# A change to a kernel

A Trainium2 kernel in Tile for eight cores. Each change is traced through the code before it is run; then its result is given, and at the end why.

## The inputs

From the reference program:

~~~python
kernel_name = 'mk_seq_preln_d1_jaxref_r4_8b9ab8'
~~~

The reference program's inputs, by name, type and shape, before any split over the cores:

~~~text
L0_attn_x: bfloat16 [2, 1024, 512]
L0_attn_Wq: bfloat16 [512, 64]
L0_attn_Wk: bfloat16 [512, 64]
L0_attn_Wv: bfloat16 [512, 128]
L0_attn_Wo: bfloat16 [128, 512]
L0_attn_Wb: bfloat16 [512, 64]
L0_attn_bb: bfloat16 [64]
L0_attn_Wd: bfloat16 [512, 64]
L0_attn_bd: bfloat16 [64]
L0_ffn_w1: bfloat16 [1408, 512]
L0_ffn_w2: bfloat16 [1408, 512]
L0_ffn_w3: bfloat16 [512, 1408]
~~~

## The kernel

This version passes the check below.

~~~python
import numpy as np
import ml_dtypes
from concourse import mybir
import concourse.bass as bass
from concourse.libnrt import PhysicalAddress, get_dma_mask_from_physical, logical_to_physical_core_id
A = mybir.AluOpType
F = mybir.ActivationFunctionType
ET = mybir.EngineType
BF = mybir.dt.bfloat16
F32 = mybir.dt.float32
F16 = mybir.dt.float16
I16 = mybir.dt.int16
U16 = mybir.dt.uint16
ALL8 = ("core_a", "core_b", "hbm")
EPS_LN = 1e-5
EPS_Q = 1e-8
NW = 1408 * 512
LEV = [64, 32, 16, 8, 4]
NLEV = len(LEV)
NCOL = 9
def input_shard_spec():
    return {
        "L0_attn_x": ("core_a", ("core_b", "hbm"), None),
        "L0_ffn_w1": (ALL8, None),
        "L0_ffn_w2": (ALL8, None),
        "L0_ffn_w3": (ALL8, None),
    }
def _tables():
    C = 128
    r = np.arange(C)[:, None]
    t = np.arange(C)[None, :]
    M = np.zeros((C, NCOL + 1, C), np.float32)
    M[:, 0] = -1.0 * (r <= t)
    for i, b in enumerate(LEV):
        mid = t // (2 * b) * 2 * b + b
        M[:, 1 + i] = -1.0 * np.where(t < mid, (r > t) & (r < mid), (r >= mid) & (r <= t))
    for j in range(3):
        M[:, 6 + j] = -1.0 * ((r <= t) & (r > 4 * (t // 4) + j))
    M[:, 9] = -1.0 * (r > t)
    mask = np.zeros((C, 3, C), np.float32)
    s = np.arange(C)[:, None]
    mask[:, 0] = (s // 4 == t // 4) & (s <= t)
    for i, b in ((1, 4), (2, 8)):
        mask[:, i] = (s // (2 * b) == t // (2 * b)) & (s % (2 * b) < b) & (t % (2 * b) >= b)
    return M.reshape(C, -1), mask.reshape(C, -1)
def kernel(tc, ins, outs):
    nc = tc.nc
    out = outs[0]
    G8 = [list(range(8))]
    x = ins["L0_attn_x"]
    M_np, mask_np = _tables()
    mt_d = nc.inline_tensor(M_np.astype(np.float16), name="mt")
    mk_d = nc.inline_tensor(mask_np.astype(np.float16), name="mk")
    id_d = nc.inline_tensor(np.eye(128, dtype=np.float32).astype(ml_dtypes.bfloat16), name="ident")
    cm_np = np.zeros((8, 128, 5), np.float32)
    for c in range(8):
        m = [1.0 if j < c % 4 else 0.0 for j in range(3)]
        cm_np[c, :] = [1 - m[1], 1 - m[2], m[0], m[1], m[2]]
    cm_d = nc.inline_tensor(cm_np, name="coremask")
    v, s, pe, gp, sy = nc.vector, nc.scalar, nc.tensor, nc.gpsimd, nc.sync
    with tc.sbuf_pool(name="sb", bufs=1) as sb, tc.psum_pool(name="ps", bufs=1) as ps:
        def T(shape, dt, name):
            return sb.tile(shape, dt, name=name)
        def P(tag, shape=None, dt=F32, name=None):
            return ps.tile(shape or [128, 512], dt, name=name or tag, tag=tag)
        MP = [(0, 2), (2, 6), (6, 11)]
        KP = [(0, 6), (6, 11)]
        gall = T([128, 8, 4], F32, "gall")
        sall = T([128, 8, 130], BF, "sall")
        w12all = [T([128, 8, (b - a) * 128], BF, f"w12all{i}") for i, (a, b) in enumerate(MP)]
        w3all = [T([128, 8, (b - a) * 64], BF, f"w3all{i}") for i, (a, b) in enumerate(KP)]
        land = [T([128, 8, 512], BF, "land0"), T([128, 8, 256], BF, "land1"), T([128, 8, 256], BF, "land2")]
        shared = [gall, sall] + w12all + w3all + land
        with tc.collective(replica_groups=G8, shared_outs=[t[:] for t in shared], sems=13) as cc, \
                tc.manual_schedule(engines={ET.PE, ET.Activation, ET.DVE, ET.SP, ET.Pool}):
            sem = iter(cc.sems)
            def bcast(dst, src):
                h = next(sem)
                inc = cc.remote_dma_broadcast_einops(dst[:], src, remote_sem=h, repeat="R p f -> S p R f")
                cc.wait_inc(h, inc, acquire=[dst[:]])
            s.preload_act_table_set("natural_log_exp_and_others")
            x_sb = T([128, 2, 512], BF, "x_sb")
            W3 = T([128, 3, 4, 64], BF, "W3")
            Wv = T([128, 4, 128], BF, "Wv")
            Wq = T([128, 4, 64], BF, "Wq")
            stage = T([128, 4, 64], BF, "stage_wb")
            v4 = lambda nm: ins[nm][:, :].rearrange("(p a) k -> p a k", a=4)
            w12 = [T([88, 2, 512], BF, f"w{i}s") for i in (1, 2)]
            w3s = T([64, 1408], BF, "w3s")
            Mt = T([128, 1280], F16, "Mt")
            mk = T([128, 384], F16, "mk")
            wo = T([128, 512], BF, "wo")
            cm = T([128, 5], F32, "cm")
            ident = T([128, 128], BF, "ident_sb")
            bb = T([128, 128], BF, "bb")
            bdc = T([128, 1], BF, "bdc")
            sy.dma_start(out=x_sb[:, 0, :], in_=x[0, 0:128, :])
            sy.dma_start(out=x_sb[:, 1, :], in_=x[0, 128:256, :])
            sy.dma_start(out=stage[:], in_=v4("L0_attn_Wb"))
            sy.dma_start(out=W3[:, 1], in_=v4("L0_attn_Wd"))
            sy.dma_start(out=W3[:, 2], in_=v4("L0_attn_Wk"))
            sy.dma_start(out=w12[0][:], in_=ins["L0_ffn_w1"][:, :].rearrange("(j p) d -> p j d", j=2))
            sy.dma_start(out=Mt[:, 1152:1280], in_=mt_d[:, 1152:1280])
            sy.dma_start(out=Wv[:], in_=v4("L0_attn_Wv"))
            sy.dma_start(out=w12[1][:], in_=ins["L0_ffn_w2"][:, :].rearrange("(j p) d -> p j d", j=2))
            sy.dma_start(out=w3s[:], in_=ins["L0_ffn_w3"][:, :])
            sy.dma_start(out=Mt[:, 0:1152], in_=mt_d[:, 0:1152])
            sy.dma_start(out=Wq[:], in_=v4("L0_attn_Wq"))
            sy.dma_start(out=wo[:], in_=ins["L0_attn_Wo"][:, :])
            pid_sp = sy.partition_id()
            sy.dma_start(out=cm[:], in_=cm_d[bass.ds(pid_sp, 1), :, :].rearrange("o p f -> (o p) f"))
            gp.dma_start(out=ident[:], in_=id_d[:, :])
            for i, nm in enumerate(("L0_attn_bb", "L0_attn_bd")):
                gp.dma_start(out=bb[:, i * 64:(i + 1) * 64], in_=ins[nm][:].rearrange("(o k) -> o k", o=1).to_broadcast([128, 64]))
            ones = T([128, 128], BF, "ones")
            gp.memset(ones[:], 1.0)
            onesf = T([128, 128], F32, "onesf")
            gp.memset(onesf[:], 1.0)
            neg = T([128, 128], F16, "neg")
            gp.memset(neg[:], -1.0)
            for c in range(2):
                gp.dma_start(out=bdc[c * 64:(c + 1) * 64, :], in_=ins["L0_attn_bd"][:].rearrange("(k o) -> k o", o=1))
            kz = T([128, 516], BF, "kz")
            gp.memset(kz[:], 0.0)
            tl = T([128, 2], F32, "tl")
            gp.memset(tl[:], 1.0)
            dmy = T([128, 128], BF, "dmy")
            v.memset(dmy[:], 0.0)
            epst = T([128, 1], F32, "epst")
            v.memset(epst[:], EPS_LN)
            gpart = T([128, 4], F32, "gpart")
            v.memset(gpart[:], 0.0)
            s_send = T([128, 130], BF, "s_send")
            v.memset(s_send[:, 128:130], 0.0)
            pid_v = v.partition_id()
            base_v = (pid_v // 4) * 4
            s.activation(W3[:, 0], stage[:], F.Copy, scale=-1.0)
            def fill(dst, n):
                for _ in range(n):
                    pe.matmul(dst[:, 0:128], lhsT=dmy[:], rhs=dmy[:], start=True, stop=True)
            fill(P("b4", name="DM"), 35)
            def stats(src, tag):
                st = T([128, 6], F32, "st" + tag)
                v.bn_stats(st[:], src)
                mv = T([128, 2], F32, "mv" + tag)
                return lambda: (v.bn_aggr(mv[:], st[:]), mv)[1]
            rs, sd, dg, dr = {}, {}, {}, {}
            def rstd(c, mv):
                lv = T([128, 1], F32, f"lv{c}")
                s.activation(lv[:], mv[:, 1:2], F.Ln, bias=epst[:])
                rs[c], sd[c] = T([128, 1], F32, f"rs{c}"), T([128, 1], F32, f"sd{c}")
                dg[c], dr[c] = T([128, 128], BF, f"dg{c}"), T([128, 128], F32, f"dr{c}")
                s.activation(sd[c][:], lv[:], F.Exp, scale=0.5)
                s.activation(rs[c][:], lv[:], F.Exp, scale=-0.5)
                gp.tensor_scalar(out=dr[c][:], in0=ident[:], scalar1=rs[c][:], scalar2=None, op0=A.mult)
            def diag(c):
                v.tensor_scalar(out=dg[c][:], in0=ident[:], scalar1=sd[c][:], scalar2=None, op0=A.mult)
            xT = T([128, 4, 256], BF, "xT")
            xc = T([128, 2, 512], BF, "xc")
            tpx = [P("b3", [128, 4, 128], BF, "tpx0"), P("b7", [128, 4, 128], BF, "tpx1")]
            TM = [P(f"b{c}", name=f"TM{c}") for c in range(2)]
            KM = P("b4", name="KM")
            V = P("b2", name="V")
            def xpose(c):
                for a in range(4):
                    pe.transpose(tpx[c][:, a, :], xc[:, c, :].rearrange("p (d a) -> p a d", a=4)[:, a, :], ident[:])
            def proj(c):
                cs = slice(c * 128, (c + 1) * 128)
                for a in range(4):
                    pe.matmul(TM[c][:, 0:192], lhsT=xT[:, a, cs], rhs=W3[:, :, a, :], start=(a == 0), stop=False)
                pe.matmul(TM[c][:, 0:128], lhsT=dg[c][:], rhs=bb[:], start=False, stop=True)
            def projv(c):
                cs = slice(c * 128, (c + 1) * 128)
                for a in range(4):
                    pe.matmul(V[:, c * 128:(c + 1) * 128], lhsT=xT[:, a, cs], rhs=Wv[:, a, :], start=(a == 0), stop=(a == 3))
            def projk(c, g, w):
                cs = slice(c * 128, (c + 1) * 128)
                o = (KM if g else V)[c * 64:(c + 1) * 64, g * 128:(g + 1) * 128]
                for a in range(4):
                    pe.matmul(o, lhsT=w[:, a, :], rhs=xT[:, a, cs], start=(a == 0), stop=(a == 3))
            ab = T([88, 2, 1024], BF, "ab")
            ab3 = T([64, 1408], BF, "ab3")
            def absw(dst, src):
                v.tensor_scalar(out=dst.bitcast(U16), in0=src.bitcast(U16), scalar1=0x7FFF, scalar2=None, op0=A.bitwise_and)
            raw12 = T([128, 1408], BF, "raw12")
            tpw = {}
            def wpose(i, mm=(0, 11)):
                if i < 2:
                    tp = tpw[i] = P(f"b{5 + i}", [128, 4, 176], BF, f"tpw{i}")
                    for k in range(4):
                        for j in range(2):
                            pe.transpose(tp[:, k, j * 88:(j + 1) * 88], w12[i][:, j, k * 128:(k + 1) * 128], ident[0:88, 0:88])
                else:
                    if 2 not in tpw:
                        tpw[2] = P("b6", [128, 11, 64], BF, "tpw3")
                    tp = tpw[2]
                    for m in range(*mm):
                        pe.transpose(tp[:, m, :], w3s[:, m:1408:11], ident[0:64, 0:64])
            def wevac(i, p, f):
                a, b = MP[p]
                o = raw12[:, a * 128:b * 128].rearrange("p (q m w k) -> p w k q m", q=16, w=2, k=4)[:, i]
                f(o, tpw[i][:].rearrange("p k (q m) -> p k q m", m=11)[:, :, :, a:b])
            e = T([128, 2, 128], F32, "e")
            u = T([128, 2, 128], F32, "u")
            l = T([128, 2, 128], F32, "l")
            L = T([128, 2, 64], F16, "L")
            Lf = L[:].rearrange("p c k -> p (c k)")
            dtm = T([128, 2, 64], F32, "dtm")
            dk = T([128, 2, 64], F32, "dk")
            vsb = T([128, 2, 128], BF, "vsb")
            ek = T([128, 128], F32, "ek")
            uk = T([128, 128], F32, "uk")
            lk = T([128, 128], F32, "lk")
            zt = T([128, 2, 64], F32, "zt")
            rk = T([128, 128], F32, "rk")
            dt = T([128, 128], F32, "dt")
            nm = T([128, 1], F32, "nm")
            def sp_u(dst, src):
                v.tensor_scalar(out=dst, in0=src, scalar1=1e18, scalar2=1.0, op0=A.min, op1=A.add)
            def sp_L(c):
                v.tensor_tensor(out=L[:, c], in0=zt[:, c], in1=l[:, c, 0:64], op=A.max)
            def sp_d(c):
                v.scalar_tensor_tensor(out=dtm[:, c], in0=TM[c][:, 64:128], scalar=rs[c][:], in1=l[:, c, 64:128], op0=A.mult, op1=A.max)
            def sp_z(c):
                v.tensor_scalar(out=zt[:, c], in0=TM[c][:, 0:64], scalar1=rs[c][:], scalar2=6.0e4, op0=A.mult, op1=A.min)
            GP = None
            def magsum(i):
                src, n, k1 = (ab[:, i], 88, 8) if i < 2 else (ab3, 64, 11)
                for k in range(k1):
                    pe.matmul(GP[:, i:i + 1], lhsT=src[:, k * 128:(k + 1) * 128], rhs=ones[0:n, 0:1], start=(k == 0), stop=(k == k1 - 1))
            mv0 = stats(x_sb[:, 0], "a0")()
            v.tensor_scalar(out=nm[:], in0=mv0[:, 0:1], scalar1=-1.0, scalar2=None, op0=A.mult)
            s.activation(xc[:, 0], x_sb[:, 0], F.Identity, bias=nm[:])
            xpose(0)
            mv1 = stats(x_sb[:, 1], "a1")()
            v.tensor_scalar(out=xc[:, 1], in0=x_sb[:, 1], scalar1=mv1[:, 0:1], scalar2=None, op0=A.subtract)
            v.tensor_scalar(out=bb[:, 0:64], in0=bb[:, 0:64], scalar1=-1.0, scalar2=None, op0=A.mult)
            rstd(0, mv0)
            rstd(1, mv1)
            bdf = T([128, 1], F32, "bdf")
            gp.tensor_copy(bdf[:], bdc[:])
            gp.dma_start(out=mk[:], in_=mk_d[:, :])
            xpose(1)
            v.tensor_copy(xT[:, :, 0:128], tpx[0][:])
            diag(0)
            v.tensor_copy(xT[:, :, 128:256], tpx[1][:])
            diag(1)
            proj(0)
            proj(1)
            s.activation(e[:, 0], TM[0][:, 0:128], F.Exp, scale=rs[0][:])
            s.activation(e[:, 1], TM[1][:, 0:128], F.Exp, scale=rs[1][:])
            wpose(0)
            wevac(0, 0, s.copy)
            sp_z(0)
            sp_u(u[:, 0], e[:, 0])
            sp_u(u[:, 1], e[:, 1])
            sp_z(1)
            s.activation(l[:, 0], u[:, 0], F.Ln)
            s.activation(l[:, 1], u[:, 1], F.Ln)
            wevac(0, 1, s.copy)
            projv(0)
            projv(1)
            for c in range(2):
                pe.matmul(V[c * 64:(c + 1) * 64, 256:384], lhsT=onesf[:, 0:64], rhs=dr[c][:], start=True, stop=True)
            for c in range(2):
                projk(c, 2, W3[:, 1])
            s.copy(rk[:], V[:, 256:384])
            sp_L(0)
            sp_L(1)
            for c in range(2):
                s.activation(vsb[:, c], V[:, c * 128:(c + 1) * 128], F.Copy, scale=rs[c][:])
            wevac(0, 2, s.copy)
            GP = P("b3", name="GP")
            sp_d(0)
            sp_d(1)
            for c in range(2):
                v.scalar_tensor_tensor(out=dk[:, c], in0=TM[c][:, 128:192], scalar=rs[c][:], in1=dtm[:, c], op0=A.mult, op1=A.mult)
            v.tensor_tensor(out=dt[:], in0=KM[:, 256:384], in1=rk[:], op=A.mult)
            absw(ab[:, 0], w12[0][:].rearrange("p j d -> p (j d)"))
            s.activation(ek[:], dt[:], F.Exp, bias=bdf[:])
            sfx = Mt[:, 1152:1280]
            SU = P("b7", name="SU")
            pe.matmul(SU[:, 64:128], lhsT=sfx, rhs=L[:, 1, :], start=True, stop=True)
            pe.matmul(SU[:, 128:192], lhsT=sfx, rhs=L[:, 0, :], start=True, stop=True)
            pe.matmul(SU[:, 0:64], lhsT=sfx, rhs=L[:, 0, :], start=True, stop=False)
            pe.matmul(SU[:, 0:64], lhsT=neg[:], rhs=L[:, 1, :], start=False, stop=True)
            for h in range(2):
                hs = slice(h * 64, h * 64 + 64)
                pe.matmul(SU[hs, 192:193], lhsT=L[:, 0, :], rhs=neg[:, 0:1], start=True, stop=False)
                pe.matmul(SU[hs, 192:193], lhsT=L[:, 1, :], rhs=neg[:, 0:1], start=False, stop=True)
            pe.matmul(SU[64:128, 193:194], lhsT=L[:, 0, :], rhs=neg[:, 0:1], start=True, stop=True)
            wpose(1)
            absw(ab[:, 1], w12[1][:].rearrange("p j d -> p (j d)"))
            sp_u(uk[:], ek[:])
            absw(ab3[:], w3s[:])
            for i in range(3):
                magsum(i)
            v.tensor_copy(gpart[:, 0:3], GP[:, 0:3])
            bcast(gall, gpart[:])
            es = T([128, 192], F32, "es")
            s.activation(es[:], SU[:, 0:192], F.Exp)
            s.activation(s_send[:, 128:129], SU[:, 192:193], F.Exp)
            s.activation(tl[64:128, 0:1], SU[64:128, 193:194], F.Exp)
            s.activation(lk[:], uk[:], F.Ln)
            for p in range(3):
                wevac(1, p, s.copy)
            for c in range(2):
                projk(c, 1, W3[:, 2])
            DA = P("b5", name="DA")
            pe.matmul(DA[:], lhsT=Lf, rhs=Mt[:, 512:1024], start=True, stop=True)
            ks = T([128, 192], BF, "ks")
            v.tensor_tensor(out=ks[:, 0:128], in0=es[:, 0:128], in1=dk[:].rearrange("p c k -> p (c k)"), op=A.mult)
            v.tensor_tensor(out=ks[:, 128:192], in0=es[:, 128:192], in1=dk[:, 0], op=A.mult)
            dkm = T([128, 128], F32, "dkm")
            dkb = T([128, 128], BF, "dkb")
            v.scalar_tensor_tensor(out=dkm[:], in0=dt[:], scalar=bdf[:], in1=lk[:], op0=A.add, op1=A.max)
            v.tensor_tensor(out=dkm[:], in0=dkm[:], in1=rk[:], op=A.mult)
            E = T([128, NCOL, 128], BF, "E")
            Ef = E[:].rearrange("p n t -> p (n t)")
            s.activation(Ef[:, 512:1024], DA[:], F.Exp)
            wom = T([128, 1], F32, "wom")
            woj = T([128, 512], BF, "woj")
            woc = T([128, 512], BF, "woc")
            s.activation(woj[:], wo[:], F.Copy, scale=1.0 / 512, accum_out=wom[:])
            ST = P("b1", name="ST")
            for h in range(2):
                hs = slice(h * 64, h * 64 + 64)
                for c in range(2):
                    pe.matmul(ST[hs, 0:128], lhsT=ks[:, c * 64:(c + 1) * 64], rhs=vsb[:, c, :], start=(c == 0), stop=(c == 1))
            pe.matmul(ST[64:128, 128:256], lhsT=ks[:, 128:192], rhs=vsb[:, 0, :], start=True, stop=True)
            for c in range(2):
                projk(c, 0, Wq)
            GD = P("b7", name="GD")
            GA = GD[:, 0:32]
            pe.matmul(GA, lhsT=onesf[:], rhs=gall[:].rearrange("p r f -> p (r f)"), start=True, stop=True)
            pe.matmul(GD[:, 128:256], lhsT=Lf, rhs=Mt[:, 1024:1152], start=True, stop=True)
            DB = P("b0", name="DB")
            pe.matmul(DB[:], lhsT=Lf, rhs=Mt[:, 0:512], start=True, stop=True)
            qb = T([128, 128], BF, "qb")
            v.tensor_copy(s_send[:, 0:128], ST[:, 0:128])
            v.tensor_tensor(out=qb[:], in0=V[:, 0:128], in1=rk[:], op=A.mult)
            bcast(sall, s_send[:])
            v.tensor_tensor(out=dkb[:], in0=KM[:, 128:256], in1=dkm[:], op=A.mult)
            wpose(2)
            gam = T([128, 4], F32, "gam")
            inv = T([128, 4], F32, "inv")
            v.tensor_reduce(out=gam[:], in_=GA.rearrange("p (r f) -> p f r", r=8), axis=mybir.AxisListType.X, op=A.add)
            v.tensor_copy(kz[:].rearrange("p (j s) -> p j s", s=129)[:, :, 0:128:4], dkb[:].rearrange("p (t j) -> p j t", j=4))
            s.activation(Ef[:, 1024:1152], GD[:, 128:256], F.Exp)
            s.activation(Ef[:, 0:512], DB[:], F.Exp)
            raw3 = T([128, 704], BF, "raw3")
            SC, OT, Y = {}, {}, {}
            for c in range(2):
                SC[c] = P("b3" if c else "b5", name=f"SC{c}")
            Q = T([128, NCOL, 128], BF, "Q")
            K = T([128, NLEV, 128], BF, "K")
            def qmul(a, b):
                v.tensor_tensor(out=Q[:, a:b], in0=E[:, a:b], in1=qb[:].unsqueeze(1).to_broadcast([128, b - a, 128]), op=A.mult)
            def kmul(a, b):
                v.tensor_tensor(out=K[:, a:b], in0=E[:, 1 + a:1 + b], in1=dkb[:].unsqueeze(1).to_broadcast([128, b - a, 128]), op=A.mult)
            cp = T([128, 3], F32, "cp")
            gp.tensor_scalar(out=cp[:], in0=cm[:, 2:5], scalar1=tl[:, 0:1], scalar2=None, op0=A.mult)
            v.tensor_scalar(out=inv[:], in0=gam[:], scalar1=1.0 / NW, scalar2=EPS_Q, op0=A.mult, op1=A.add)
            gp.tensor_tensor(out=Q[:, 8], in0=E[:, 8], in1=qb[:], op=A.mult)
            qmul(4, 8)
            v.reciprocal(inv[:], inv[:])
            kmul(3, 5)
            qmul(1, 4)
            gp.tensor_tensor(out=Q[:, 0], in0=E[:, 0], in1=qb[:], op=A.mult)
            kmul(0, 3)
            q12 = T([128, 176, 2, 4], I16, "q12")
            q3 = T([128, 704], I16, "q3")
            s12 = T([128, 1408], BF, "s12")
            s3 = T([128, 704], BF, "s3")
            r12 = raw12[:].rearrange("p (i w k) -> p i w k", w=2, k=4)
            q12f = q12[:].rearrange("p i w k -> p (i w k)")
            am = T([128, 2, 512], BF, "am")
            def score_a():
                for j in range(4):
                    for c in range(2):
                        rows = slice(c * 64, (c + 1) * 64)
                        rhs = qb[rows, :] if j == 3 else Q[rows, 6 + j, :]
                        pe.matmul(SC[c][:, 0:128], lhsT=kz[rows, j * 128:(j + 1) * 128], rhs=rhs, start=(j == 0), stop=(j == 3))
                for i, li in ((1, 4), (2, 3)):
                    for c in range(2):
                        rows = slice(c * 64, (c + 1) * 64)
                        pe.matmul(SC[c][:, i * 128:(i + 1) * 128], lhsT=K[rows, li, :], rhs=Q[rows, 1 + li, :], start=True, stop=True)
            def score_b(c):
                rows = slice(c * 64, (c + 1) * 64)
                S = SC[c]
                for li in range(3):
                    b = LEV[li]
                    for p0 in range(0, 128, 2 * b):
                        pe.matmul(S[p0:p0 + b, 384 + p0 + b:384 + p0 + 2 * b], lhsT=K[rows, li, p0:p0 + b], rhs=Q[rows, 1 + li, p0 + b:p0 + 2 * b], start=True, stop=True)
            def attend(c, lo, hi):
                o = OT[c][:, 0:128]
                for i in range(lo, hi):
                    pe.matmul(o, lhsT=vsb[:, c, :], rhs=am[:, c, i * 128:(i + 1) * 128], start=(i == 0), stop=False)
            Qw = T([128, 3, 128], BF, "Qw")
            def incoming(c):
                rows = slice(c * 64, (c + 1) * 64)
                o = OT[c][:, 0:128]
                for j in (2, 1, 0):
                    pe.matmul(o, lhsT=Sl[rows, j, :], rhs=Qw[rows, j], start=False, stop=(j == 0))
            oT = T([128, 256], BF, "oT")
            yT = T([128, 2, 4, 128], BF, "yT")
            sq = T([128, 2, 4, 128], BF, "sq")
            rb = T([128, 2, 128], F32, "rb")
            rl = T([128, 2, 128], F32, "rl")
            x2T = T([128, 2, 4, 128], BF, "x2T")
            ysb = T([128, 2, 512], F32, "ysb")
            YT, SS = {}, {}
            def centred_x(c, h):
                b = (("b5", "b6") if c else ("b4", "b1"))[h]
                YT.setdefault(c, {})[h] = P(b, [128, 2, 128], F32, f"YT{c}{b}")
                for a in (2 * h, 2 * h + 1):
                    pe.matmul(YT[c][a // 2][:, a % 2], lhsT=xc[:, c, a * 128:(a + 1) * 128], rhs=ident[:], start=(a % 2 == 0), stop=False)
            def centred_o(c):
                for a in range(4):
                    pe.matmul(YT[c][a // 2][:, a % 2], lhsT=woc[:, a * 128:(a + 1) * 128], rhs=oT[:, c * 128:(c + 1) * 128], start=False, stop=(a % 2 == 1))
            def sq_out(c, h):
                s.activation(sq[:, c, 2 * h:2 * h + 2], YT[c][h][:], F.Square)
                v.tensor_copy(yT[:, c, 2 - 2 * h:4 - 2 * h], YT[c][1 - h][:])
            def sumsq(c):
                SS[c] = P("b3", [128, 128], F32, f"SS{c}")
                for a in range(4):
                    pe.matmul(SS[c][:], lhsT=ones[:], rhs=sq[:, c, a], start=(a == 0), stop=(a == 3))
            def rstd_y(c):
                s.activation(rl[:, c], SS[c][:], F.Ln, scale=1.0 / 512, bias=epst[:])
                s.activation(rb[:, c], rl[:, c], F.Exp, scale=-0.5)
            def scale_y(c):
                v.tensor_tensor(out=x2T[:, c], in0=yT[:, c], in1=rb[:, c].unsqueeze(1).to_broadcast([128, 4, 128]), op=A.mult)
            def rows_x(c):
                Y[c] = P("b7", name=f"Y{c}")
                pe.matmul(Y[c][:], lhsT=ident[:], rhs=x_sb[:, c, :], start=True, stop=False)
            def rows_o(c):
                pe.matmul(Y[c][:], lhsT=oT[:, c * 128:(c + 1) * 128], rhs=wo[:], start=False, stop=True)
            def quant_v(p):
                a, b = MP[p][0] * 16, MP[p][1] * 16
                for w in range(2):
                    v.tensor_scalar(out=q12[:, a:b, w, :], in0=r12[:, a:b, w, :], scalar1=inv[:, w:w + 1], scalar2=1.0, op0=A.mult, op1=A.min)
                quant_b(p)
            def quant_a(p):
                a, b = MP[p][0] * 16, MP[p][1] * 16
                for w in range(2):
                    s.activation(q12[:, a:b, w, :], r12[:, a:b, w, :], F.Copy, scale=inv[:, w:w + 1])
            def quant_b(p):
                a, b = MP[p][0] * 128, MP[p][1] * 128
                v.tensor_scalar(out=s12[:, a:b], in0=q12f[:, a:b], scalar1=1.0, scalar2=-1.0, op0=A.min, op1=A.max)
                bcast(w12all[p], s12[:, a:b])
            quant_a(0)
            S0 = T([128, 128], BF, "S0")
            s.copy(S0[64:128], ST[64:128, 128:256])
            s.copy(raw3[:], tpw[2][:].rearrange("p m h -> p (m h)"))
            rows_x(0)
            for c in range(2):
                fill(SC[c][:, 384:512], 1)
            score_a()
            score_b(0)
            score_b(1)
            centred_x(0, 0)
            centred_x(0, 1)
            tt = T([128, 2], F32, "tt")
            cw = T([128, 2], F32, "cw")
            Sl = T([128, 3, 128], BF, "Sl")
            quant_b(0)
            v.tensor_tensor(out=tt[:], in0=sall[:, bass.ds(base_v + 1, 2), 128], in1=cm[:, 0:2], op=A.max)
            gp.tensor_scalar(out=cw[:], in0=cp[:, 0:2], scalar1=tt[:, 1:2], scalar2=None, op0=A.mult)
            gp.tensor_scalar(out=Qw[:, 0], in0=Q[:, 0], scalar1=cw[:, 0:1], scalar2=tt[:, 0:1], op0=A.mult, op1=A.mult)
            s.activation(Qw[:, 2], Q[:, 0], F.Copy, scale=cp[:, 2:3])
            v.tensor_tensor(out=am[:, 0, 0:384], in0=SC[0][:, 0:384], in1=mk[:], op=A.mult)
            s.copy(am[:, 0, 384:512], SC[0][:, 384:512])
            s.activation(Qw[:, 1], Q[:, 0], F.Copy, scale=cw[:, 1:2])
            v.tensor_copy(Sl[:], sall[:, bass.ds(base_v, 3), 0:128])
            v.tensor_tensor(out=am[:, 1, 0:384], in0=SC[1][:, 0:384], in1=mk[:], op=A.mult)
            s.copy(am[:, 1, 384:512], SC[1][:, 384:512])
            v.tensor_scalar(out=woc[:], in0=wo[:], scalar1=wom[:], scalar2=None, op0=A.subtract)
            OT[0] = P("b2", name="OT0")
            attend(0, 0, 4)
            centred_x(1, 1)
            incoming(0)
            OT[1] = P("b0", name="OT1")
            attend(1, 0, 4)
            s.copy(oT[:, 0:128], OT[0][:, 0:128])
            quant_v(1)
            centred_o(0)
            pe.matmul(OT[1][:, 0:128], lhsT=S0[64:128], rhs=Q[64:128, 0, :], start=False, stop=False)
            incoming(1)
            centred_x(1, 0)
            sq_out(0, 0)
            s.copy(oT[:, 128:256], OT[1][:, 0:128])
            sq_out(0, 1)
            quant_v(2)
            v.tensor_scalar(out=q3[:], in0=raw3[:], scalar1=inv[:, 2:3], scalar2=1.0, op0=A.mult, op1=A.min)
            rows_o(0)
            sumsq(0)
            rstd_y(0)
            centred_o(1)
            sq_out(1, 0)
            sq_out(1, 1)
            scale_y(0)
            hid = T([128, 2, 11, 128], BF, "hid")
            GR = [(0, 2), (2, 4), (4, 6), (6, 8), (8, 10), (10, 11)]
            XB = [4, 1, 5, 6, 2]
            xn = [0]
            def up(c, g, raw=False):
                m0, m1 = GR[g]
                n = m1 - m0
                X = P(f"b{XB[xn[0] % 5]}", [128, 2, 2, 128], F32, f"X{c}_{g}")
                xn[0] += 1
                for w in range(2):
                    for m in range(m0, m1):
                        pi = [i for i, (a, b) in enumerate(MP) if a <= m < b][0]
                        st8 = (MP[pi][1] - MP[pi][0]) * 8
                        wv = w12all[pi][:].rearrange("p r f -> p (r f)").rearrange("p (c s) -> p s c", s=st8)
                        for k in range(4):
                            pe.matmul(X[:, w, m - m0, :], lhsT=wv[:, (m - MP[pi][0]) * 8 + w * 4 + k, :], rhs=(yT if raw else x2T)[:, c, k, :], start=(k == 0), stop=(k == 3))
                return X
            def gate(c, g, X, raw=False):
                m0, m1 = GR[g]
                n = m1 - m0
                sg = sb.tile([128, 2, 128], F32, name="sg", tag="sg", bufs=3)
                s.activation(sg[:, 0:n], X[:, 0, 0:n], F.Sigmoid)
                (gp if raw else v).tensor_tensor(out=hid[:, c, m0:m1, :], in0=X[:, 1, 0:n], in1=sg[:, 0:n], op=A.mult)
            def scaled(c, X):
                Xs = sb.tile([128, 2, 2, 128], F32, name="Xs", tag="Xs", bufs=4)
                v.tensor_tensor(out=Xs[:], in0=X[:], in1=rb[:, c].unsqueeze(1).unsqueeze(1).to_broadcast([128, 2, 2, 128]), op=A.mult)
                return Xs
            def down(c, d0, d1, m0=0, m1=11):
                for m in range(m0, m1):
                    pi = [i for i, (a, b) in enumerate(KP) if a <= m < b][0]
                    wv = w3all[pi][:].rearrange("p r (m d) -> p m r d", d=64)
                    pe.matmul(Z[c, d0][:, d0 * 64:d1 * 64], lhsT=hid[:, c, m, :], rhs=wv[:, m - KP[pi][0], d0:d1], start=(m == 0), stop=(m == 10))
            def settle(c, d0, d1):
                v.tensor_tensor(out=zsb[:, c, d0:d1], in0=Z[c, d0 // 64][:, d0:d1], in1=ysb[:, c, d0:d1], op=A.add)
            zsb = T([128, 2, 512], BF, "zsb")
            Z = {}
            X = up(0, 0, True)
            sumsq(1)
            rstd_y(1)
            s.preload_act_table_set("sigmoid_and_others")
            s.copy(ysb[:, 0], Y[0][:])
            Xs = [scaled(0, X)]
            v.tensor_scalar(out=s3[:], in0=q3[:], scalar1=-1.0, scalar2=None, op0=A.max)
            for i in range(len(KP)):
                bcast(w3all[i], s3[:, KP[i][0] * 64:KP[i][1] * 64])
            X = up(1, 0, True)
            Xs.append(scaled(1, X))
            scale_y(1)
            gate(0, 0, Xs[0], True)
            gate(1, 0, Xs[1], True)
            for c, g in ((0, 1), (0, 2), (1, 1), (0, 3), (0, 4), (0, 5)):
                gate(c, g, up(c, g))
                if (c, g) == (1, 1):
                    Y[1] = P("b0", name="Y1")
                    pe.matmul(Y[1][:], lhsT=oT[:, 128:256], rhs=wo[:], start=True, stop=True)
                    v.tensor_tensor(out=ysb[:, 1], in0=Y[1][:], in1=x_sb[:, 1], op=A.add)
            Z[0, 0] = P("b3", name="Z0")
            down(0, 0, 8)
            settle(0, 0, 512)
            for g in range(2, 6):
                gate(1, g, up(1, g))
            pieces = [(0, 0, 512, 1), (1, 0, 256, 2), (1, 256, 512, 2)]
            for i, b in enumerate(("b0", "b7", "b3", "b2")):
                Z[1, 2 * i] = P(b, name=f"Z1{i}")
            down(1, 0, 2, 0, 8)
            down(1, 2, 4, 0, 8)
            down(1, 0, 2, 8, 11)
            settle(1, 0, 128)
            down(1, 2, 4, 8, 11)
            settle(1, 128, 256)
            for i in (2, 3):
                down(1, 2 * i, 2 * i + 2)
                settle(1, 128 * i, 128 * i + 128)
            psem = list(sem)[:6]
            ov = out[:, :, :].rearrange("b t d -> (b t) d").rearrange("(r c p) d -> c p r d", c=2, p=128)
            for arm in tc.SwitchCoreId([ET.Pool, ET.SP], n=128):
                r = arm.logical % 8
                phys = [logical_to_physical_core_id(arm.logical - r + q, arm.node_id_4, trn_type="TRN2") for q in range(8)]
                masks = [get_dma_mask_from_physical(p, phys[0]) for p in phys]
                pa = PhysicalAddress.from_phys(phys[0], node_id=arm.node_id_4)
                for i, (c, d0, d1, n) in enumerate(pieces):
                    w = (d1 - d0) // n
                    for p in range(0, d1 - d0 if r else 0, w):
                        cc.remote_dma(land[i][:, r, p:p + w], zsb[:, c, d0 + p:d0 + p + w], remote_sem=psem[2 * i + (r >= 4)], pid=pa.pnc, routing_id=pa.rid, dma_engine_mask=masks[r])
                    if not r:
                        sy.dma_start(out=ov[c][:, 0, d0:d1], in_=zsb[:, c, d0:d1])
                        for h, (a, b) in enumerate(((1, 4), (4, 8))):
                            cc.wait_inc(psem[2 * i + h], n * sum(bin(masks[q]).count("1") for q in range(a, b)), acquire=[land[i][:, a:b]])
                            sy.dma_start(out=ov[c][:, a:b, d0:d1], in_=land[i][:, a:b])
~~~

## The check

Each version is built for the chip and then run in the instruction-level simulator with its race detector on. The run must end, and the outputs must be finite and agree with the reference within bounds. A version can fail by a data race, a semaphore race, a deadlock, NaN or inf, wrong values, a read of memory that it has not written, or a refusal by the build. The simulator fills memory that was never written with NaN and refuses most reads of bytes that still belong to an earlier tile. Tile gives a tile its slot at its first write; tiles of one tag take their slots in the order in which the code first writes them, while other ready work may be reordered; a deadlock over slots is found when the kernel is built. The race detector takes semaphore waits and drains, with what follows from them, as order. Queue order serves between TensorE's matmuls and transposes, except in the row-tile case below; on another engine it does not order a compute instruction's write after an earlier compute instruction's read, whatever the distance. It also counts as data races, when nothing orders them, two engines on one PSUM bank and 32-partition quadrant, reads included; two matmuls from different row tiles of one tiling mode into one bank and quadrant; and two Pool instructions in which different Q7 cores both read or both write the same 16 partitions, the cores being counted from each operand's start partition. A wait on an engine's compute instruction covers its earlier compute instructions. Most reads of SBUF or PSUM bytes last written under another tensor's name are refused, padding included.

## Change 1, to the kernel above

~~~diff
--- before.py
+++ after.py
@@ -245,19 +245,20 @@
             diag(0)
             v.tensor_copy(xT[:, :, 128:256], tpx[1][:])
             diag(1)
+            wpose(0)
             proj(0)
             proj(1)
+            wevac(0, 0, s.copy)
+            wevac(0, 1, s.copy)
             s.activation(e[:, 0], TM[0][:, 0:128], F.Exp, scale=rs[0][:])
             s.activation(e[:, 1], TM[1][:, 0:128], F.Exp, scale=rs[1][:])
-            wpose(0)
-            wevac(0, 0, s.copy)
+            absw(ab[:, 0], w12[0][:].rearrange("p j d -> p (j d)"))
+            sp_u(u[:, 0], e[:, 0])
             sp_z(0)
-            sp_u(u[:, 0], e[:, 0])
             sp_u(u[:, 1], e[:, 1])
             sp_z(1)
             s.activation(l[:, 0], u[:, 0], F.Ln)
             s.activation(l[:, 1], u[:, 1], F.Ln)
-            wevac(0, 1, s.copy)
             projv(0)
             projv(1)
             for c in range(2):
@@ -269,15 +270,13 @@
             sp_L(1)
             for c in range(2):
                 s.activation(vsb[:, c], V[:, c * 128:(c + 1) * 128], F.Copy, scale=rs[c][:])
-            wevac(0, 2, s.copy)
             GP = P("b3", name="GP")
             sp_d(0)
             sp_d(1)
             for c in range(2):
                 v.scalar_tensor_tensor(out=dk[:, c], in0=TM[c][:, 128:192], scalar=rs[c][:], in1=dtm[:, c], op0=A.mult, op1=A.mult)
             v.tensor_tensor(out=dt[:], in0=KM[:, 256:384], in1=rk[:], op=A.mult)
-            absw(ab[:, 0], w12[0][:].rearrange("p j d -> p (j d)"))
-            s.activation(ek[:], dt[:], F.Exp, bias=bdf[:])
+            absw(ab[:, 1], w12[1][:].rearrange("p j d -> p (j d)"))
             sfx = Mt[:, 1152:1280]
             SU = P("b7", name="SU")
             pe.matmul(SU[:, 64:128], lhsT=sfx, rhs=L[:, 1, :], start=True, stop=True)
@@ -290,20 +289,13 @@
                 pe.matmul(SU[hs, 192:193], lhsT=L[:, 1, :], rhs=neg[:, 0:1], start=False, stop=True)
             pe.matmul(SU[64:128, 193:194], lhsT=L[:, 0, :], rhs=neg[:, 0:1], start=True, stop=True)
             wpose(1)
-            absw(ab[:, 1], w12[1][:].rearrange("p j d -> p (j d)"))
-            sp_u(uk[:], ek[:])
-            absw(ab3[:], w3s[:])
-            for i in range(3):
-                magsum(i)
-            v.tensor_copy(gpart[:, 0:3], GP[:, 0:3])
-            bcast(gall, gpart[:])
             es = T([128, 192], F32, "es")
             s.activation(es[:], SU[:, 0:192], F.Exp)
+            s.activation(ek[:], dt[:], F.Exp, bias=bdf[:])
             s.activation(s_send[:, 128:129], SU[:, 192:193], F.Exp)
             s.activation(tl[64:128, 0:1], SU[64:128, 193:194], F.Exp)
-            s.activation(lk[:], uk[:], F.Ln)
-            for p in range(3):
-                wevac(1, p, s.copy)
+            wevac(0, 2, s.copy)
+            magsum(0)
             for c in range(2):
                 projk(c, 1, W3[:, 2])
             DA = P("b5", name="DA")
@@ -311,10 +303,13 @@
             ks = T([128, 192], BF, "ks")
             v.tensor_tensor(out=ks[:, 0:128], in0=es[:, 0:128], in1=dk[:].rearrange("p c k -> p (c k)"), op=A.mult)
             v.tensor_tensor(out=ks[:, 128:192], in0=es[:, 128:192], in1=dk[:, 0], op=A.mult)
+            sp_u(uk[:], ek[:])
+            s.activation(lk[:], uk[:], F.Ln)
+            for p in range(3):
+                wevac(1, p, s.copy)
+            absw(ab3[:], w3s[:])
             dkm = T([128, 128], F32, "dkm")
             dkb = T([128, 128], BF, "dkb")
-            v.scalar_tensor_tensor(out=dkm[:], in0=dt[:], scalar=bdf[:], in1=lk[:], op0=A.add, op1=A.max)
-            v.tensor_tensor(out=dkm[:], in0=dkm[:], in1=rk[:], op=A.mult)
             E = T([128, NCOL, 128], BF, "E")
             Ef = E[:].rearrange("p n t -> p (n t)")
             s.activation(Ef[:, 512:1024], DA[:], F.Exp)
@@ -328,6 +323,14 @@
                 for c in range(2):
                     pe.matmul(ST[hs, 0:128], lhsT=ks[:, c * 64:(c + 1) * 64], rhs=vsb[:, c, :], start=(c == 0), stop=(c == 1))
             pe.matmul(ST[64:128, 128:256], lhsT=ks[:, 128:192], rhs=vsb[:, 0, :], start=True, stop=True)
+            magsum(1)
+            magsum(2)
+            v.tensor_copy(s_send[:, 0:128], ST[:, 0:128])
+            bcast(sall, s_send[:])
+            v.scalar_tensor_tensor(out=dkm[:], in0=dt[:], scalar=bdf[:], in1=lk[:], op0=A.add, op1=A.max)
+            v.tensor_copy(gpart[:, 0:3], GP[:, 0:3])
+            bcast(gall, gpart[:])
+            v.tensor_tensor(out=dkm[:], in0=dkm[:], in1=rk[:], op=A.mult)
             for c in range(2):
                 projk(c, 0, Wq)
             GD = P("b7", name="GD")
@@ -337,9 +340,7 @@
             DB = P("b0", name="DB")
             pe.matmul(DB[:], lhsT=Lf, rhs=Mt[:, 0:512], start=True, stop=True)
             qb = T([128, 128], BF, "qb")
-            v.tensor_copy(s_send[:, 0:128], ST[:, 0:128])
             v.tensor_tensor(out=qb[:], in0=V[:, 0:128], in1=rk[:], op=A.mult)
-            bcast(sall, s_send[:])
             v.tensor_tensor(out=dkb[:], in0=KM[:, 128:256], in1=dkm[:], op=A.mult)
             wpose(2)
             gam = T([128, 4], F32, "gam")
~~~

### Trace

1. Hunks in order.
   - Hunk 1: `wpose(0)` (tag b5, `tpw0`) moves ahead of `proj(0)`. `wevac(0, 0, s.copy)` and `wevac(0, 1, s.copy)` move ahead of the two `e` exponentials. `absw(ab[:, 0], ...)` moves ahead of `sp_u(u[:, 0], ...)`, which now precedes `sp_z(0)`.
   - Hunk 2: `wevac(0, 2)` leaves the place before GP. `absw(ab[:, 1], ...)` takes the place of `absw(ab[:, 0])`, and `ek` leaves.
   - Hunk 3: `magsum`, the `gpart` copy and `bcast(gall)` leave. `ek` lands after `es`; `wevac(0, 2)` and `magsum(0)` land before `projk(c, 1)`. `sp_u(uk)`, `lk`, `wevac(1, p)` and `absw(ab3)` leave.
   - Hunk 4: those four land after `ks`.
   - Hunk 5: after ST come `magsum(1)`, `magsum(2)`, the `s_send` copy, `bcast(sall)`, `dkm`, the `gpart` copy, `bcast(gall)` and the second `dkm`.
   - Hunk 6: the old `s_send` copy and `bcast(sall)` go.

2. Bank b5: `tpw0` → `DA` → `SC0`. `tpw0` is written by the eight transposes of `wpose(0)` and read by `wevac(0,0)`, `(0,1)` and `(0,2)`. Does DA's first write precede the last reader in code? No: `wevac(0, 2, s.copy)` stands above `DA = P("b5", name="DA")`. PE therefore waits at DA for ScalarE to pass `es`, `ek`, the two SU reads and `wevac(0,2)`. `es` needs SU, earlier on PE; `ek` needs `dt`, which needs KM columns 256:384 (earlier on PE) and `rk` (earlier on ScalarE). No cycle at this point.

3. Bank b3: `tpx0` → `GP` → `SC1`. `tpx0`'s only reader is the first `xT` copy. GP's first write is now `magsum(0)`. Column 0 takes 8 matmuls from k=0 to k=7 and closes; columns 1 and 2 follow much later. Does a later `start=True` spoil column 0? By the Trainium skill's PSUM page it clears bits over the bank, not data, and column 0 receives no further add. `v.tensor_copy(gpart[:, 0:3], GP[:, 0:3])` reads after all three in code, and SC1's fill is later.

4. Is each `magsum` operand written first? `ab[:,0]` comes from DVE before `u`; `ab[:,1]` from DVE after `dt`; `ab3` from DVE after `sp_u(uk)`. All stand above their matmuls. The two `absw` writes of `ab` address separate halves.

5. DVE/ScalarE/PE cycle check over hunks 3–5.
   - DVE: `dt`, `absw(ab1)`, `ks` (needs `es`), `uk` (needs `ek`), `absw(ab3)`, `s_send` copy (needs ST), `dkm` (needs `lk`), `gpart` copy (needs GP), second `dkm`.
   - ScalarE: `es`, `ek`, SU reads, `wevac(0,2)`, `lk` (needs `uk`), `wevac(1,p)`, `Ef` (needs DA).
   - PE: SU, `wpose(1)`, `magsum(0)`, `projk(c,1)`, DA, ST (needs `ks`), `magsum(1)`, `magsum(2)` (needs `ab3`), `projk(c,0)`, GA (needs `gall`).
   - `ks` needs only `es`; `uk` needs only `ek`; `lk` needs `uk`; ST needs `ks`; `magsum(2)` needs `ab3`, which precedes the `s_send` copy. Every edge points back in code, so the order is acyclic.

6. Other tags. b6: `tpw1` is read by `wevac(1,p)`, still above `wpose(2)`, its successor. b7: SU is read by `es`, `s_send[:,128:129]` and `tl`, all above GD. b1: ST needs TM1 free; `dk`, its last reader, precedes `ks`. b0: DB follows all TM0 readers.

7. Could the `e` exponentials and `sp_z` now meet on a TM bank? `sp_u(u[:, 0], e[:, 0])` now stands ahead of `sp_z(0)` on DVE, so `e0` has completed. For c=1, `sp_u(u[:, 1], e[:, 1])` stands ahead of `sp_z(1)`. KM: DVE's `dt` read against `projk(c,1)` is a same-tile pair, which Tile serializes.

8. Broadcasts. `sall` now draws the first semaphore and `gall` the second; every core runs the same code, so the mapping agrees. There are still seven draws (2+3+2), leaving six of 13 for `psem`. Is `s_send` complete when sent? Columns 128:130 come from the memset and the SU exponential, columns 0:128 from the copy just above `bcast(sall, s_send[:])`. `gpart` column 3 is the memset, and 0:3 are copied above its send. If the `sall` wait holds back the `gall` send, all eight cores have sent `sall` first, without needing `gall`: ST does not read `gall`. GA is further down.

9. `dkm` is written, then scaled in place, with two unrelated DVE copies between; `dkb` reads it afterwards. `lk` is written above the first `dkm`. No shape, allocation or operand form changes, so legality and space are as before.

10. Nothing found fails. The riskiest new access is DA's reuse of b5 after the postponed `wevac(0, 2, s.copy)`, closed by that line standing before DA's matmul, with ScalarE's predecessors not depending on DA. The forecast is a pass.

Verdict before the run: it passes the check (chance of passing: 90 in 100).

### Result

The version passed the check.

## Why change 1 passed

A near version read memory that it had not written, or went out of bounds:

~~~text
concourse.bass_interp.WorkerFailure: Worker process crashed during simulation: 1 (exit code 1), 2 (exit code 1), 3 (exit code 1), 4 (exit code 1), 5 (exit code 1), 6 (exit code 1), 7 (exit code 1), 8 (exit code 1)
Worker 1 raised RuntimeError: Attempt to read data for sbuf tensor gall_100 (id: 6) accessed memory that's uninitialized
(The other workers' errors are in this exception's `raised`, and on stderr.)
~~~

From that version to this one:

~~~diff
--- before.py
+++ after.py
@@ -326,4 +326,10 @@
             magsum(1)
             magsum(2)
+            v.tensor_copy(s_send[:, 0:128], ST[:, 0:128])
+            bcast(sall, s_send[:])
+            v.scalar_tensor_tensor(out=dkm[:], in0=dt[:], scalar=bdf[:], in1=lk[:], op0=A.add, op1=A.max)
+            v.tensor_copy(gpart[:, 0:3], GP[:, 0:3])
+            bcast(gall, gpart[:])
+            v.tensor_tensor(out=dkm[:], in0=dkm[:], in1=rk[:], op=A.mult)
             for c in range(2):
                 projk(c, 0, Wq)
@@ -335,11 +341,5 @@
             pe.matmul(DB[:], lhsT=Lf, rhs=Mt[:, 0:512], start=True, stop=True)
             qb = T([128, 128], BF, "qb")
-            v.tensor_copy(s_send[:, 0:128], ST[:, 0:128])
-            v.scalar_tensor_tensor(out=dkm[:], in0=dt[:], scalar=bdf[:], in1=lk[:], op0=A.add, op1=A.max)
-            v.tensor_copy(gpart[:, 0:3], GP[:, 0:3])
-            bcast(gall, gpart[:])
-            v.tensor_tensor(out=dkm[:], in0=dkm[:], in1=rk[:], op=A.mult)
             v.tensor_tensor(out=qb[:], in0=V[:, 0:128], in1=rk[:], op=A.mult)
-            bcast(sall, s_send[:])
             v.tensor_tensor(out=dkb[:], in0=KM[:, 128:256], in1=dkm[:], op=A.mult)
             wpose(2)
~~~

The order that could most easily have broken is that between the write of `gall` and its read. `GA` is filled by `pe.matmul(GA, lhsT=onesf[:], rhs=gall[:]...)`, and `gall` is written only by `bcast(gall, gpart[:])`, which also announces the count with `acquire=[dst[:]]`.

Of the reads and writes of the acquired buffer, `wait_inc` holds only later ones, so a read that the code places above the `bcast` gets no wait. In this version the `gpart` copy and `bcast(gall, ...)` stand above `GD = P("b7", name="GD")` and the GA matmul, so the matmul waits for all peers' pushes.

In the near version the same lines stood below the `DB` matmul, and so below the GA matmul. That read came first in program order, and the simulator answered "sbuf tensor gall_100 (id: 6) accessed memory that's uninitialized". The message does not name the reader; the GA matmul is the only printed one.

That is how `wait_inc` is defined; the message shows its effect. The moved slot waits close as well: `wevac(0, 2, s.copy)` stands above the first write of `DA` on b5, and all three `magsum` calls stand above the `gpart` copy. The original kernel had `bcast(gall, ...)` above GA too.

On a chip. No chip run of this version is shown, and a pass in the simulator leaves that open.

The trace in hindsight. Step 8 comes nearest to the deciding point: it places both sends and ends "GA is further down", yet never says that the acquire covers only reads placed after it, which is what the near version broke. Its worry, "If the `sall` wait holds back the `gall` send", needed no answer, though the ground it gives is true: by default the wait executes nothing and holds no engine or send, so no such hold exists. Its seven draws (2+3+2) and six left of 13 recount correctly. Step 9 miscounts: only one DVE copy, that into `gpart`, stands between the two `dkm` writes, since `bcast(gall, gpart[:])` is a send; the order of `dkm` is not affected. Step 10 named b5 reuse as the riskiest access; that order is sound, but the near run shows the `gall` read was nearer to failure. The pass settles the cycle question of step 5 for the build.

To carry over. When a broadcast is moved, check that every read of its landing buffer still stands below the `wait_inc` that acquires it; a read above it gets no wait and can find unwritten memory.
